# A change to a kernel

A Trainium2 kernel in raw Bass. Each change is traced through the code before it is run; then its result is given, and at the end why.

## The inputs

The reference program's inputs, by name, type and shape:

~~~text
x: float32 [4, 1024, 512]
ctx_768: float32 [4, 1024, 384]
L0_xattn_Wq: float32 [512, 1024]
L0_xattn_Wk: float32 [384, 1024]
L0_xattn_Wv: float32 [384, 1024]
L0_xattn_Wo: float32 [1024, 512]
L0_xattn_bo: float32 [512]
L0_xattn_gamma: float32 [512]
L0_xattn_beta: float32 [512]
L1_xattn_norm_w: float32 [512]
L1_xattn_wq: float32 [512, 512]
L1_xattn_wkv: float32 [384, 1024]
L1_xattn_wout: float32 [512, 512]
~~~

## The kernel

This version passes the check below.

~~~python
from contextlib import ExitStack
import numpy as np
import concourse.bass as bass
from concourse import mybir
F32 = mybir.dt.float32
F32R = mybir.dt.float32r
F16 = mybir.dt.float16
ALU = mybir.AluOpType
ACT = mybir.ActivationFunctionType
AX = mybir.AxisListType
B, S, D, DC = 4, 1024, 512, 384
P = 128
TT = S // P
HALF = 512
HT = HALF // P
XC, CC = D // P, DC // P
HEADS = 16
D0, D1 = 64, D // HEADS
G0, G1 = P // D0, P // D1
TURNS0, TURNS1 = HEADS // G0, HEADS // G1
KT = S // P
LN_EPS = RMS_EPS = 1e-5
L2_EPS = 1e-12
QK_SCALE = 64.0
RING = 8
BANKS = 3
C_RING = 2
TURN = [(b, l, p) for b in range(B) for l in (0, 1) for p in range((TURNS0, TURNS1)[l])]
N_TURNS = len(TURN)
HEADS_OF = [(G0, G1)[l] for _, l, _ in TURN]
WIDTH_OF = [(D0, D1)[l] for _, l, _ in TURN]
UNITS_OF = [g // 2 for g in HEADS_OF]
def first_turn(b, l):
    return TURN.index((b, l, 0))
class Entry:
    def __init__(self, kind, t, i=0):
        self.kind, self.t, self.i = kind, t, i
        self.full = self.act = self.dve = self.high = self.rope = None
        self.banks, self.before = (), ()
WORK = ("R", "T", "q", "k", "v", "kr", "qr", "kT", "qT", "den", "out", "ct", "xt")
ACT_FREES = ("T", "v", "den", "ct", "xt")
HIGHS = ("q", "k", "kT", "qT")
def E(kind, t, *which):
    return [Entry(kind, t, i) for i in (which or (0,))]
def rowmaxes(t, half):
    return [Entry("R", t, (half, n, qt)) for n in range(2) for qt in range(HT)]
def transposed(l, b, half, *cs):
    return [Entry("xt", (b, l), (c, half)) for c in cs]
def context(b, *ts):
    s = []
    for t in ts:
        s += E("ct", b, t)
        if b > 0 and t + C_RING < TT:
            s += E("load_c", b, t + C_RING)
    return s
class Step:
    def __init__(self, t, n, kts, late=False):
        self.t, self.n, self.kts, self.late = t, n, kts, late
        self.first, self.fill, self.rest = [], [], []
def layer0_fill(t):
    b, _, p = TURN[t]
    nx, ah, prev = t + 1, t + 2, t - 1
    s = [[] for _ in range(8)]
    if p > 0:
        s[0] += E("out", prev, 2)
        s[1] += E("out", prev, 3)
    if prev >= 0:
        s[0] += E("den", prev, 1)
        s[1] += E("recip", prev, 1)
        s[2] += E("norm_o", prev, 1)
    s[0] += E("T", t, 1)
    if p == 0:
        s[0] += E("k", nx, 1)
    if p < TURNS0 - 1:
        s[1] += E("q", nx, 1)
        s[2] += E("v", nx, 0)
        s[3] += E("v", nx, 1)
    else:
        s[0] += E("v", nx, 0)
        s[1] += E("v", nx, 1)
        s[3] += E("kT", nx, 0)
    if prev >= 0:
        s[2] += E("out", prev, 4)
        s[3] += E("out", prev, 5)
        s[4] += E("out", prev, 6)
        s[5] += E("out", prev, 7)
        if TURN[prev][1] == 1:
            s[5] += E("swap", b, 1)
    s[4] += E("den", t, 0)
    s[5] += E("recip", t, 0)
    s[6] += E("norm_o", t, 0)
    if p < TURNS0 - 1:
        s[4] += E("T", nx, 0)
        if p < TURNS0 - 2:
            s[5] += E("q", ah, 0)
            s[6] += E("k", ah, 0)
            s[7] += E("k", ah, 1)
        else:
            s[6] += E("kr", ah, 0)
            s[7] += E("kr", ah, 1)
        s[6] += E("out", t, 0)
        s[7] += E("out", t, 1)
    else:
        s[4] += E("kT", nx, 1)
        s[5] += E("kr", ah, 0)
        s[6] += E("out", t, 0, 1, 2, 3) + E("norm_a", (b, 1), 0) + E("norm_b", (b, 1), 0)
        s[7] += (E("den", t, 1) + E("kr", ah, 1) + transposed(1, b, 0, 0, 1, 2, 3) + E("qr", nx, 0) + E("v", ah, 0)
                 + E("recip", t, 1) + E("v", ah, 1) + E("norm_o", t, 1) + E("qT", nx, 0))
    return s
def layer1_fill(t):
    b, _, p = TURN[t]
    nx, ah, prev = t + 1, t + 2, t - 1
    last = b == B - 1
    s = [[] for _ in range(16)]
    if p == 0:
        s[0] += E("out", prev, 4, 5, 6, 7) + E("norm_a", (b, 1), 1)
        s[1] += E("norm_b", (b, 1), 1)
        s[2] += transposed(1, b, 1, 0, 1, 2, 3)
        if not last:
            s[2] += E("load_x", b + 1) + E("load_c", b + 1, *range(C_RING))
        s[3] += E("qr", t, 1)
        s[6] += E("qT", t, 1)
        s[7] += E("kT", nx, 0)
        s[8] += E("kT", nx, 1)
        s[9] += E("qr", nx, 0)
        s[10] += E("qr", nx, 1)
        s[14] += E("qT", nx, 0)
        s[15] += E("qT", nx, 1)
    else:
        s[0] += E("den", prev, 1)
        s[2] += E("recip", prev, 1)
        s[4] += E("norm_o", prev, 1)
    if p in (1, 2):
        s[1] += E("kr", nx, 0)
        s[2] += E("kr", nx, 1)
        s[3] += E("v", nx, 0)
        s[5] += E("kT", nx, 0)
        s[6] += E("kT", nx, 1)
        s[7] += E("v", nx, 1)
        s[9] += E("qr", nx, 0)
        s[10] += E("qr", nx, 1)
        s[14] += E("qT", nx, 0)
        s[15] += E("qT", nx, 1)
        if not last:
            s[5] += E("norm_a", (b + 1, 0), p - 1)
            s[6] += E("norm_b", (b + 1, 0), p - 1)
            if p == 2:
                for at, ts in ((8, (0,)), (11, (1, 2)), (12, (3,)), (13, (4,)), (14, (5,)), (15, (6, 7))):
                    s[at] += context(b + 1, *ts)
    if p == 3 and not last:
        s[1] += E("k", nx, 0)
        s[2] += E("k", nx, 1)
        s[3] += transposed(0, b + 1, 0, 0, 1, 2, 3)
        s[4] += E("q", nx, 0)
        s[5] += transposed(0, b + 1, 1, 0, 1)
        s[6] += transposed(0, b + 1, 1, 2, 3)
        s[7] += E("q", nx, 1)
        s[9] += E("v", nx, 0)
        s[10] += E("v", nx, 1)
        s[12] += E("T", nx, 0)
    if p > 0:
        for i in range(4):
            s[4 + i] += E("out", prev, 4 + i)
    s[8] += E("den", t, 0)
    s[10] += E("recip", t, 0)
    s[12] += E("norm_o", t, 0)
    for i in range(4):
        s[12 + i] += E("out", t, i)
    if p == 3 and not last:
        s[15] += E("swap", b + 1, 0) + E("k", ah, 0) + E("q", ah, 0)
    return s
def make_plan():
    first = Step(None, None, ())
    first.fill = (context(0, *range(TT)) + E("k", 0, 0, 1) + E("norm_a", (0, 0), 0) + E("norm_b", (0, 0), 0)
                  + transposed(0, 0, 0, 0, 1, 2, 3) + E("q", 0, 0) + E("norm_a", (0, 0), 1) + E("norm_b", (0, 0), 1)
                  + rowmaxes(0, 0) + transposed(0, 0, 1, 0, 1, 2, 3) + E("q", 0, 1) + E("T", 0, 0) + E("v", 0, 0, 1)
                  + rowmaxes(0, 1) + E("k", 1, 0) + E("q", 1, 0))
    first.late = True
    steps = [first]
    for t, (b, l, p) in enumerate(TURN):
        n_steps = 16 if l else 8
        fill = (layer0_fill, layer1_fill)[l](t)
        maxima, per_step = [], [0] * n_steps
        if t + 1 < N_TURNS and TURN[t + 1][1] == 0:
            maxima = rowmaxes(t + 1, 0) + rowmaxes(t + 1, 1)
            per_step = [0] * 5 + [1, 1, 1, 2, 1, 1, 1, 2, 2, 2, 2] if l else [2] * 8
        per = KT * 2 // n_steps
        for i in range(n_steps):
            k0 = i * per % KT
            st = Step(t, i * per // KT, tuple(range(k0, k0 + per)), l == 0 and p == TURNS0 - 1 and i == n_steps - 1)
            mine, maxima = maxima[:per_step[i]], maxima[per_step[i]:]
            st.first, st.rest = mine[:-1], mine[-1:]
            st.fill = fill[i]
            steps.append(st)
    end = Step(None, None, ())
    t = N_TURNS - 1
    end.fill = E("den", t, 1) + E("recip", t, 1) + E("norm_o", t, 1) + E("out", t, 4, 5, 6, 7)
    steps.append(end)
    def uses_weights(e, t):
        return e.kind in ("q", "k", "v", "kr", "qr") and e.t == t
    def uses_out(e, t):
        return e.kind == "out" and e.t == t
    for uses, load in ((uses_weights, "load_w"), (uses_out, "load_wo")):
        for t in range(N_TURNS - 2):
            st = [st for st in steps if any(uses(e, t) for e in st.fill)][-1]
            at = [n for n, e in enumerate(st.fill) if uses(e, t)][-1]
            st.fill.insert(at + 1, Entry(load, t + 2))
    return steps
PLAN = make_plan()
def in_order(st):
    return st.first + st.fill + st.rest
def number():
    items = {}
    last = [None] * BANKS
    n = {"full": 0, "act": 0, "dve": 0, "high": 0, "rope": 0}
    for st in PLAN:
        lasts = [e for e in st.fill if e.kind in WORK][-1:]
        for e in in_order(st):
            items[e.kind, e.t, e.i] = e
            if e.kind not in WORK:
                continue
            if e.kind == "R":
                e.banks = (0, 1)
            else:
                free = range(BANKS)
                if st.rest:
                    free = (2,) if e in lasts else (0, 1)
                e.banks = (min(free, key=lambda b: (last[b].full if last[b] else 0, b)),)
            e.before = list({last[b].full: last[b] for b in e.banks if last[b]}.values())
            for field, has in (("full", True), ("act", e.kind in ACT_FREES), ("dve", e.kind not in ACT_FREES),
                               ("high", e.kind in HIGHS), ("rope", e.kind in ("kr", "qr"))):
                if has:
                    n[field] += 1
            e.full = n["full"]
            if e.kind in ACT_FREES:
                e.act = n["act"]
            else:
                e.dve = n["dve"]
            if e.kind in HIGHS:
                e.high = n["high"]
            if e.kind in ("kr", "qr"):
                e.rope = n["rope"]
            for b in e.banks:
                last[b] = e
    return items
ITEM = number()
UNIT = [(t, n, kt, u) for t in range(N_TURNS) for n in range(2) for kt in range(KT) for u in range(UNITS_OF[t])]
UNIT_NO = {unit: i for i, unit in enumerate(UNIT)}
ADD_NO = {}
for unit in UNIT:
    if unit[2] > 0:
        ADD_NO[unit] = len(ADD_NO) + 1
def block_no(t, n, kt):
    return (2 * t + n) * KT + kt + 1
def half_no(t, n):
    return 2 * t + n + 1
def adds_after(t, n, kt, u):
    return ADD_NO[t, n, max(kt, 1), u]
def turn0_no(t):
    b, _, p = TURN[t]
    return b * TURNS0 + p
def norm_no(which, half):
    b, l = which
    return 4 * b + 2 * l + half + 1
def build(nc, rows, x, ctx_in, wq0, wk0, wv0, wo0, bo, gamma, beta, norm_w, wq1, wkv1, wout1,
          cos_t, sin_t, ident_t, out):
    kv1 = wkv1.rearrange("(c p) n -> p c n", p=P)
    WEIGHTS = ({"q": wq0.rearrange("(c p) n -> p c n", p=P), "k": wk0.rearrange("(c p) n -> p c n", p=P),
                "v": wv0.rearrange("(c p) n -> p c n", p=P), "o": wo0},
               {"q": wq1.rearrange("(c p) n -> p c n", p=P), "k": kv1[:, :, 0:D], "v": kv1[:, :, D:2 * D],
                "o": wout1})
    x_rows = x.rearrange("b (t p) d -> b p t d", p=P)
    c_rows = ctx_in.rearrange("b (t p) d -> b p t d", p=P)
    out_rows = out.rearrange("b (t p) d -> b p t d", p=P)
    def tokens(half):
        return slice(half * HALF, (half + 1) * HALF)
    def tile(t):
        return slice(t * P, (t + 1) * P)
    def tiles_of(half):
        return slice(half * HT, (half + 1) * HT)
    with ExitStack() as ctx:
        def sb(name, shape, dt=F32, scope=ctx):
            return scope.enter_context(nc.sbuf_tensor(name, shape, dt))
        def sem(name):
            return ctx.enter_context(nc.semaphore(name))
        ident = sb("ident", [P, P])
        ident_r = sb("ident_r", [P, P], F32R)
        ones_r = sb("ones_r", [P, P], F32R)
        ones = [sb("ones_scaled", [P, D0]), sb("ones_plain", [P, D1])]
        cos = sb("cos", [P, TT, D1])
        sin = sb("sin", [P, TT, D1])
        affine = sb("affine", [P, 3, XC])
        bo_all = sb("bo_all", [P, D])
        power = sb("power", [P, HT * G1])
        gate = sb("gate", [P, 2])
        stats = sb("stats", [P, TT, 6])
        mv = sb("mv", [P, TT, 2])
        mean_sq = sb("mean_sq", [P, TT])
        var_eps = sb("var_eps", [P, TT])
        rstd = sb("rstd", [P, TT])
        resid = sb("resid", [P, TT, D])
        stage = sb("stage", [P, TT, D])
        c_ring = sb("c_ring", [P, C_RING, DC])
        hT = sb("hT", [P, XC, S])
        cT = sb("cT", [P, CC, S])
        wq = [sb(f"wq{i}", [P, XC, P]) for i in range(2)]
        wk = [sb(f"wk{i}", [P, CC, P]) for i in range(2)]
        wv = [sb(f"wv{i}", [P, CC, P]) for i in range(2)]
        wo = [sb(f"wo{i}", [P, D]) for i in range(2)]
        v_tok = [sb(f"v_tok{i}", [P, KT, P]) for i in range(2)]
        probs = sb("probs", [P, RING, 2, HALF])
        acc = [sb(f"acc{n}", [P, G1, HALF]) for n in range(2)]
        o_sum = [sb(f"o_sum{n}", [P, HALF]) for n in range(2)]
        sums = sb("sums", [P, HALF])
        recip = sb("recip", [P, HALF])
        den_t = sb("den_t", [P, G1, HT])
        recip_t = sb("recip_t", [P, G1, HT])
        tile_max = sb("tile_max", [P, HT, G0, 2])
        neg_max = sb("neg_max", [P, HT, P], F32R)
        shift = [sb(f"shift{i}", [P, S], F32R) for i in range(2)]
        raw = [sb(f"raw_{n}", [P, TT, G1, D1]) for n in ("k", "q")]
        turned = [sb(f"turned{i}", [P, HT, G1, D1]) for i in range(2)]
        squares = [sb(f"squares{i}", [P, HT * G1, D1]) for i in range(2)]
        sumsq = [sb(f"sumsq{i}", [P, HT * G1]) for i in range(2)]
        inv = [sb(f"inv{i}", [P, HT * G1]) for i in range(2)]
        high, low = {}, {}
        for i in range(2):
            with ExitStack() as scope:
                for n in ("k", "q"):
                    high[0, n, i] = sb(f"{n}_high{i}", [P, S], F32R, scope)
                    low[0, n, i] = sb(f"{n}_low{i}", [P, S], F32R, scope)
            with ExitStack() as scope:
                for n in ("k", "q"):
                    high[1, n, i] = sb(f"{n}1_high{i}", [P, S], F16, scope)
                    low[1, n, i] = sb(f"{n}1_low{i}", [P, S], F16, scope)
            room = sb(f"operands{i}", [P, 4, S])
        scores = ctx.enter_context(nc.psum_tensor("scores", [P, 4, HALF], F32))
        o_acc = ctx.enter_context(nc.psum_tensor("o_acc", [P, HALF], F32))
        work = ctx.enter_context(nc.psum_tensor("work", [P, BANKS, HALF], F32))
        first_c = (probs[:, 0:3, :, :].rearrange("p r a n -> p (r a n)").rearrange("p (t d) -> p t d", d=DC))
        ident_in = sem("ident_in")
        affine_in = sem("affine_in")
        bias_in = sem("bias_in")
        tables_in = sem("tables_in")
        consts_ok = sem("consts_ok")
        power_ok = sem("power_ok")
        x_in = [sem(f"x_in{i}") for i in range(2)]
        c_in = [sem(f"c_in{i}") for i in range(C_RING)]
        resid_in = [sem(f"resid_in{i}") for i in range(2)]
        stored = [sem(f"stored{i}") for i in range(2)]
        w_in = [sem(f"w_in{i}") for i in range(2)]
        wo_in = [sem(f"wo_in{i}") for i in range(2)]
        bias_ok = sem("bias_ok")
        bn_ok = sem("bn_ok")
        aggr_ok = sem("aggr_ok")
        mean_sq_step = sem("mean_sq_step")
        var_ok = sem("var_ok")
        rstd_ok = sem("rstd_ok")
        xn_ok = sem("xn_ok")
        work_full = sem("work_full")
        act_freed = sem("act_freed")
        dve_freed = sem("dve_freed")
        high_ok = sem("high_ok")
        neg_max_ok = sem("neg_max_ok")
        scores_ok = sem("scores_ok")
        exp_ok = sem("exp_ok")
        add_ok = sem("add_ok")
        av_ok = sem("av_ok")
        o_copied = sem("o_copied")
        o_norm_ok = sem("o_norm_ok")
        den_out = sem("den_out")
        den_in = sem("den_in")
        recip_ok = sem("recip_ok")
        recip_out = sem("recip_out")
        recip_in = sem("recip_in")
        squares_ok = sem("squares_ok")
        sum_step = sem("sum_step")
        sumsq_ok = sem("sumsq_ok")
        turn_step = sem("turn_step")
        scaled_ok = sem("scaled_ok")
        block = ctx.enter_context(nc.Block())
        def unit_slot(t, n, kt, u):
            return UNIT_NO[t, n, kt, u] % RING
        def unit_banks(t, n, kt, u):
            first = 2 * (UNIT_NO[t, n, kt, u] % 2)
            return slice(first, first + 2)
        def wait_freed(eng, e):
            if e.act is not None:
                eng.wait_ge(act_freed, e.act)
            else:
                eng.wait_ge(dve_freed, e.dve)
        def context_tile(b, t):
            if b == 0:
                return first_c[:, t, :], c_in[t * C_RING // TT], 16
            return c_ring[:, t % C_RING, :], c_in[t % C_RING], 16 * ((b - 1) * TT // C_RING + t // C_RING + 2)
        def run(rowmax, scored, blocks, entry):
            for at, st in enumerate(PLAN):
                after = PLAN[at + 1] if at + 1 < len(PLAN) else None
                if after is not None and not st.late:
                    for kt in after.kts:
                        scored(after.t, after.n, kt)
                for e in st.first:
                    rowmax(e)
                for kt in st.kts:
                    blocks(st.t, st.n, kt)
                for e in st.fill:
                    if e.kind == "R":
                        rowmax(e)
                    else:
                        entry(e)
                for e in st.rest:
                    rowmax(e)
                if after is not None and st.late:
                    for kt in after.kts:
                        scored(after.t, after.n, kt)
        @block.sync
        def _(sp):
            def load_weights(t):
                b, l, p = TURN[t]
                if t >= 2:
                    sp.wait_ge(work_full, max(e.full for e in ITEM.values()
                                              if e.t == t - 2 and e.kind in ("q", "k", "v", "kr", "qr")))
                for name, dst in (("k", wk), ("q", wq), ("v", wv)):
                    sp.dma_start(dst[t % 2][:, :, :], WEIGHTS[l][name][:, :, p * P:(p + 1) * P]).then_inc(w_in[t % 2], 16)
            def load_out(t):
                b, l, p = TURN[t]
                if t >= 2:
                    sp.wait_ge(work_full, ITEM["out", t - 2, TT - 1].full)
                sp.dma_start(wo[t % 2][:, :], WEIGHTS[l]["o"][p * P:(p + 1) * P, :]).then_inc(wo_in[t % 2], 16)
            def load_x(b):
                for half in range(2):
                    if b > 0:
                        sp.wait_ge(work_full, ITEM["xt", (b - 1, 1), (XC - 1, half)].full)
                    sp.dma_start(stage[:, tiles_of(half), :], x_rows[b, :, tiles_of(half), :]).then_inc(x_in[half], 16)
            def load_context(b, t):
                if t >= C_RING:
                    sp.wait_ge(work_full, ITEM["ct", b, t - C_RING].full)
                elif b > 1:
                    sp.wait_ge(work_full, ITEM["ct", b - 1, TT - C_RING + t].full)
                dst, done, _ = context_tile(b, t)
                sp.dma_start(dst, c_rows[b, :, t, :]).then_inc(done, 16)
            def load_resid(b, half):
                sp.dma_start(resid[:, tiles_of(half), :], x_rows[b, :, tiles_of(half), :]).then_inc(resid_in[half], 16)
            def store(b, half):
                sp.wait_ge(dve_freed, ITEM["out", first_turn(b, 1) + TURNS1 - 1, half * HT + HT - 1].dve)
                sp.dma_start(out_rows[b, :, tiles_of(half), :], resid[:, tiles_of(half), :]).then_inc(stored[half], 16)
            def send_sums(t, n):
                g, d, no = HEADS_OF[t], WIDTH_OF[t], half_no(t, n)
                sp.wait_ge(act_freed, ITEM["den", t, n].act)
                sp.dma_start(rows[0, 0:g, tokens(n)], sums[0:(g - 1) * d + 1:d, :]).then_inc(den_out, 16)
                sp.wait_ge(den_out, 16 * no)
                sp.wait_ge(recip_ok, no - 1)
                with nc.allow_non_contiguous_dma("runs of four sums"):
                    sp.dma_start(den_t[:, 0:g, :], rows[0, 0:g, tokens(n)].rearrange("h (p j) -> p h j", j=HT)).then_inc(den_in, 16)
            def send_recips(t, n):
                g, no = HEADS_OF[t], half_no(t, n)
                sp.wait_ge(recip_ok, no)
                with nc.allow_non_contiguous_dma("runs of four reciprocals"):
                    sp.dma_start(rows[1, 0:g, tokens(n)].rearrange("h (p j) -> p h j", j=HT), recip_t[:, 0:g, :]).then_inc(recip_out, 16)
                sp.wait_ge(recip_out, 16 * no)
                sp.wait_ge(o_norm_ok, no - 1)
                for h in range(G1):
                    row = h * g // G1
                    sp.dma_start(recip[h * D1:(h + 1) * D1, :], rows[1, row:row + 1, tokens(n)].to_broadcast([D1, HALF])).then_inc(recip_in, 16)
            def entry(e):
                if e.kind == "den":
                    send_sums(e.t, e.i)
                elif e.kind == "recip":
                    send_recips(e.t, e.i)
                elif e.kind == "load_w":
                    load_weights(e.t)
                elif e.kind == "load_wo":
                    load_out(e.t)
                elif e.kind == "load_c":
                    load_context(e.t, e.i)
                elif e.kind == "load_x":
                    load_x(e.t)
                elif e.kind == "swap":
                    store(e.t - 1, e.i)
                    sp.wait_ge(stored[e.i], 16 * e.t)
                    load_resid(e.t, e.i)
            sp.dma_start(ident[:, :], ident_t).then_inc(ident_in, 16)
            for i in range(C_RING):
                ts = slice(i * TT // C_RING, (i + 1) * TT // C_RING)
                sp.dma_start(first_c[:, ts, :], c_rows[0, :, ts, :]).then_inc(c_in[i], 16)
            load_weights(0)
            load_x(0)
            with nc.allow_non_contiguous_dma("small constants, once"):
                for n, v in enumerate((gamma, beta, norm_w)):
                    sp.dma_start(affine[:, n, :], v.rearrange("(c p) -> p c", p=P)).then_inc(affine_in, 16)
            load_weights(1)
            for half in range(2):
                load_resid(0, half)
            with nc.allow_non_contiguous_dma("small constants, once"):
                sp.dma_start(bo_all[:, :], bo.rearrange("(a n) -> a n", a=1).to_broadcast([P, D])).then_inc(bias_in, 16)
                sp.dma_start(cos[:, :, :], cos_t.rearrange("(t p) d -> p t d", p=P)).then_inc(tables_in, 16)
                sp.dma_start(sin[:, :, :], sin_t.rearrange("(t p) d -> p t d", p=P)).then_inc(tables_in, 16)
            load_out(0)
            load_out(1)
            run(lambda e: None, lambda t, n, kt: None, lambda t, n, kt: None, entry)
            for half in range(2):
                store(B - 1, half)
            for half in range(2):
                sp.wait_ge(stored[half], 16 * B)
        @block.tensor
        def _(pe):
            def claim(e):
                for before in e.before:
                    wait_freed(pe, before)
            def rowmax(e):
                half, n, qt = e.i
                claim(e)
                pe.wait_ge(high_ok, ITEM["k", e.t, n].high)
                pe.wait_ge(high_ok, ITEM["q", e.t, half].high)
                par = e.t % 2
                for h in range(G0):
                    r = slice(h * D0, (h + 1) * D0)
                    mm = pe.matmul(work[:, h, :], high[0, "q", par][r, tile(half * HT + qt)], high[0, "k", par][r, tokens(n)],
                                   start=True, stop=True)
                mm.then_inc(work_full, 1)
            def scored(t, n, kt):
                par, l = t % 2, TURN[t][1]
                if kt == 0:
                    if l == 0:
                        wait_freed(pe, ITEM["k", t, 0])
                        wait_freed(pe, ITEM["q", t, n])
                        wait_freed(pe, ITEM["T", t, n])
                    else:
                        wait_freed(pe, ITEM["kT", t, 0])
                        wait_freed(pe, ITEM["qT", t, n])
                if kt == KT // 2:
                    wait_freed(pe, ITEM["k" if l == 0 else "kT", t, 1])
                kh, kl, qh, ql = high[l, "k", par], low[l, "k", par], high[l, "q", par], low[l, "q", par]
                units = [UNIT_NO[t, n, kt, u] for u in range(UNITS_OF[t])]
                if units[-1] >= 2:
                    pe.wait_ge(exp_ok, units[-1] - 1)
                first = 2 * (units[0] % 2)
                g, d = HEADS_OF[t], WIDTH_OF[t]
                if l == 0:
                    products = ((kh, qh), (kl, qh), (kh, ql), (None, shift[par]))
                else:
                    products = ((kh, qh), (kl, qh), (kh, ql), (kl, ql))
                for i, (kk, qq) in enumerate(products):
                    for h in range(g):
                        r = slice(h * d, (h + 1) * d)
                        k_rows = ones_r[r, :] if kk is None else kk[r, tile(kt)]
                        mm = pe.matmul(scores[:, first + h, :], k_rows, qq[r, tokens(n)], start=(i == 0), stop=(i == len(products) - 1))
                        if i == len(products) - 1 and h % 2 == 1:
                            mm.then_inc(scores_ok, 1)
            def attend(t, n, kt):
                par, g, d = t % 2, HEADS_OF[t], WIDTH_OF[t]
                if kt == 0 and half_no(t, n) > 1:
                    pe.wait_ge(o_copied, half_no(t, n) - 1)
                if n == 0 and kt in (0, KT // 2):
                    wait_freed(pe, ITEM["v", t, 2 * kt // KT])
                pe.wait_ge(exp_ok, UNIT_NO[t, n, kt, UNITS_OF[t] - 1] + 1)
                for h in range(g):
                    mm = pe.matmul(o_acc[h * d:(h + 1) * d, :], v_tok[par][:, kt, h * d:(h + 1) * d],
                                   probs[:, unit_slot(t, n, kt, h // 2), h % 2, :], start=(kt == 0), stop=(kt == KT - 1))
                mm.then_inc(av_ok, 1)
            def entry(e):
                if e.kind not in WORK:
                    return
                claim(e)
                par = e.t % 2 if e.kind not in ("ct", "xt") else None
                w = work[:, e.banks[0], :]
                if e.kind in ("q", "k", "v", "qr", "kr"):
                    pe.wait_ge(w_in[par], 48 * (e.t // 2 + 1))
                    b, l, p = TURN[e.t]
                    if p == 0:
                        if e.kind in ("k", "v"):
                            wait_freed(pe, ITEM["ct", b, HT * e.i + HT - 1])
                        elif e.kind in ("q", "qr"):
                            wait_freed(pe, ITEM["xt", (b, l), (XC - 1, e.i)])
                    wt = {"k": wk, "q": wq, "v": wv}[e.kind[0]][par]
                    src, n_c = (hT, XC) if e.kind[0] == "q" else (cT, CC)
                    if e.kind in ("q", "k"):
                        for c in range(n_c):
                            mm = pe.matmul(w, wt[:, c, :], src[:, c, tokens(e.i)], start=(c == 0), stop=(c == n_c - 1))
                    else:
                        for j in range(HT):
                            for c in range(n_c):
                                mm = pe.matmul(w[:, tile(j)], src[:, c, tile(HT * e.i + j)], wt[:, c, :], start=(c == 0), stop=(c == n_c - 1))
                elif e.kind == "T":
                    pe.wait_ge(neg_max_ok, 2 * turn0_no(e.t) + e.i + 1)
                    for j in range(HT):
                        mm = pe.matmul(w[:, tile(j)], neg_max[:, j, :], ident_r[:, :], start=True, stop=True)
                elif e.kind in ("kT", "qT"):
                    which = "kq".index(e.kind[0])
                    pe.wait_ge(scaled_ok, ITEM[e.kind[0] + "r", e.t, e.i].rope)
                    for j in range(HT):
                        mm = pe.transpose(w[:, tile(j)], raw[which][:, HT * e.i + j, :, :].rearrange("p h d -> p (h d)"), ident[:, :])
                elif e.kind == "den":
                    g, d = HEADS_OF[e.t], WIDTH_OF[e.t]
                    pe.wait_ge(add_ok, ADD_NO[e.t, e.i, KT - 1, UNITS_OF[e.t] - 1])
                    for h in range(g):
                        mm = pe.matmul(w[h * d:(h + 1) * d, :], ones[TURN[e.t][1]][:, 0:d], acc[e.i][:, h, :], start=True, stop=True)
                elif e.kind == "out":
                    n = e.i // HT
                    if e.i % HT == 0:
                        pe.wait_ge(o_norm_ok, half_no(e.t, n))
                        pe.wait_ge(wo_in[par], 16 * (e.t // 2 + 1))
                    mm = pe.matmul(w, o_sum[n][:, tile(e.i % HT)], wo[par][:, :], start=True, stop=True)
                elif e.kind == "ct":
                    src, done, value = context_tile(e.t, e.i)
                    pe.wait_ge(done, value)
                    for c in range(CC):
                        mm = pe.transpose(w[:, tile(c)], src[:, tile(c)], ident[:, :])
                elif e.kind == "xt":
                    c, half = e.i
                    pe.wait_ge(xn_ok, norm_no(e.t, half))
                    for j in range(HT):
                        mm = pe.transpose(w[:, tile(j)], stage[:, HT * half + j, tile(c)], ident[:, :])
                mm.then_inc(work_full, 1)
            pe.wait_ge(ident_in, 16)
            pe.wait_ge(consts_ok, 1)
            run(rowmax, scored, attend, entry)
        @block.scalar
        def _(act):
            def scored(t, n, kt):
                for u in range(UNITS_OF[t]):
                    no = UNIT_NO[t, n, kt, u]
                    if no >= RING:
                        before = UNIT[no - RING]
                        act.wait_ge(av_ok, block_no(*before[:3]))
                        act.wait_ge(add_ok, adds_after(*before))
                    act.wait_ge(scores_ok, no + 1)
                    act.activation(probs[:, no % RING, :, :], scores[:, unit_banks(t, n, kt, u), :], ACT.Exp,
                                   scale=(1.0, float(D1) ** 0.5 / QK_SCALE ** 2)[TURN[t][1]]).then_inc(exp_ok, 1)
            def attended(t, n, kt):
                if kt == KT - 1:
                    act.wait_ge(av_ok, block_no(t, n, kt))
                    act.activation(o_sum[n][:, :], o_acc[:, :], ACT.Copy).then_inc(o_copied, 1)
            def entry(e):
                if e.kind not in WORK or e.kind == "out":
                    return
                w = work[:, e.banks[0], :]
                par = e.t % 2 if e.kind not in ("ct", "xt") else None
                if e.kind in HIGHS:
                    act.wait_ge(work_full, e.full)
                    act.activation(high[TURN[e.t][1], e.kind[0], par][:, tokens(e.i)], w, ACT.Copy).then_inc(high_ok, 1)
                elif e.kind == "T":
                    act.wait_ge(work_full, e.full)
                    act.activation(shift[par][:, tokens(e.i)], w, ACT.Copy).then_inc(act_freed, 1)
                elif e.kind == "v":
                    act.wait_ge(work_full, e.full)
                    act.activation(v_tok[par][:, tiles_of(e.i), :].rearrange("p t d -> p (t d)"), w, ACT.Copy).then_inc(act_freed, 1)
                elif e.kind in ("kr", "qr"):
                    if e.rope > 2:
                        act.wait_ge(sumsq_ok, e.rope - 2)
                    act.wait_ge(work_full, e.full)
                    act.activation(squares[e.rope % 2][:, :, :].rearrange("p a d -> p (a d)"), w, ACT.Square).then_inc(squares_ok, 1)
                elif e.kind == "den":
                    if half_no(e.t, e.i) > 1:
                        act.wait_ge(den_out, 16 * (half_no(e.t, e.i) - 1))
                    act.wait_ge(work_full, e.full)
                    act.activation(sums[:, :], w, ACT.Copy).then_inc(act_freed, 1)
                elif e.kind == "ct":
                    act.wait_ge(work_full, e.full)
                    act.activation(cT[:, :, tile(e.i)], w[:, 0:DC].rearrange("p (c j) -> p c j", j=P), ACT.Copy).then_inc(act_freed, 1)
                elif e.kind == "xt":
                    c, half = e.i
                    scale, bias = ((affine[:, 0, c:c + 1], affine[:, 1, c:c + 1]), (affine[:, 2, c:c + 1], 0.0))[e.t[1]]
                    act.wait_ge(work_full, e.full)
                    act.activation(hT[:, c, tokens(half)], w, ACT.Identity, scale=scale, bias=bias).then_inc(act_freed, 1)
            act.wait_ge(affine_in, 16 * 3)
            run(lambda e: None, scored, attended, entry)
        @block.vector
        def _(dve):
            def rowmax(e):
                half, n, qt = e.i
                if (n, qt) == (0, 0) and (e.t, half) != (0, 0):
                    dve.wait_ge(neg_max_ok, 2 * turn0_no(e.t) + half)
                dve.wait_ge(work_full, e.full)
                dve.tensor_reduce(tile_max[:, qt, :, n:n + 1], work[:, 0:G0, :], AX.X, ALU.max, negate=True).then_inc(dve_freed, 1)
                if (n, qt) == (1, HT - 1):
                    dve.wait_ge(dve_freed, e.dve)
                    dve.tensor_reduce(neg_max[:, :, 0:D0 + 1:D0], tile_max[:, :, :, :], AX.X, ALU.min).then_inc(neg_max_ok, 1)
            def added(t, n, kt):
                if kt == 0:
                    return
                if kt == 1 and t > 0:
                    dve.wait_ge(work_full, ITEM["den", t - 1, n].full)
                for u in range(UNITS_OF[t]):
                    heads = slice(2 * u, 2 * u + 2)
                    dve.wait_ge(exp_ok, UNIT_NO[t, n, kt, u] + 1)
                    if kt == 1:
                        before = probs[:, unit_slot(t, n, 0, u), :, :]
                    else:
                        before = acc[n][:, heads, :]
                        dve.wait_ge(add_ok, ADD_NO[t, n, kt - 1, u])
                    dve.tensor_tensor(acc[n][:, heads, :], before, probs[:, unit_slot(t, n, kt, u), :, :], ALU.add).then_inc(add_ok, 1)
            def normalize_sums(t, n):
                dve.wait_ge(recip_in, 16 * G1 * half_no(t, n))
                dve.wait_ge(o_copied, half_no(t, n))
                dve.tensor_tensor(o_sum[n][:, :], o_sum[n][:, :], recip[:, :], ALU.mult).then_inc(o_norm_ok, 1)
            def row_stats(which, half):
                b, l = which
                no = norm_no(which, half)
                src = (stage, resid)[l]
                if l == 0:
                    dve.wait_ge(x_in[half], 16 * (b + 1))
                else:
                    dve.wait_ge(dve_freed, ITEM["out", first_turn(b, 1) - 1, half * HT + HT - 1].dve)
                for t in range(half * HT, half * HT + HT):
                    v = dve.bn_stats(stats[:, t, :], src[:, t, :])
                v.then_inc(bn_ok, 1)
                dve.wait_ge(bn_ok, no)
                dve.memset(gate[:, 0:1], 0.0)
                for t in range(half * HT, half * HT + HT):
                    v = dve.bn_aggr(mv[:, t, :], stats[:, t, :])
                v.then_inc(aggr_ok, 1)
                dve.wait_ge(aggr_ok, no)
                ts = tiles_of(half)
                if l == 0:
                    dve.tensor_scalar(var_eps[:, ts], mv[:, ts, 1], LN_EPS, None, ALU.add).then_inc(var_ok, 1)
                else:
                    step = 2 * (2 * b + half)
                    dve.tensor_tensor(mean_sq[:, ts], mv[:, ts, 0], mv[:, ts, 0], ALU.mult).then_inc(mean_sq_step, 1)
                    dve.wait_ge(mean_sq_step, step + 1)
                    dve.tensor_tensor(mean_sq[:, ts], mean_sq[:, ts], mv[:, ts, 1], ALU.add).then_inc(mean_sq_step, 1)
                    dve.wait_ge(mean_sq_step, step + 2)
                    dve.tensor_scalar(var_eps[:, ts], mean_sq[:, ts], RMS_EPS, None, ALU.add).then_inc(var_ok, 1)
            def row_norm(which, half):
                b, l = which
                if l == 1:
                    dve.wait_ge(work_full, ITEM["xt", (b, 0), (XC - 1, half)].full)
                dve.wait_ge(rstd_ok, norm_no(which, half))
                for t in range(half * HT, half * HT + HT):
                    if l == 0:
                        v = dve.tensor_scalar(stage[:, t, :], stage[:, t, :], mv[:, t, 0:1], rstd[:, t:t + 1], ALU.subtract, ALU.mult)
                    else:
                        v = dve.tensor_scalar(stage[:, t, :], resid[:, t, :], rstd[:, t:t + 1], None, ALU.mult)
                v.then_inc(xn_ok, 1)
            def rotate(e, w):
                which, no = "kq".index(e.kind[0]), e.rope
                ts, mid = tiles_of(e.i), D1 // 2
                w = w.rearrange("p (t h d) -> p t h d", t=HT, h=G1)
                c4 = cos[:, ts, :].unsqueeze(2).broadcast_to([P, HT, G1, D1])
                s4 = sin[:, ts, :].unsqueeze(2).broadcast_to([P, HT, G1, D1])
                dve.wait_ge(squares_ok, no)
                dve.tensor_tensor(raw[which][:, ts, :, :], w, c4, ALU.mult)
                if no > 2:
                    dve.wait_ge(scaled_ok, no - 2)
                dve.tensor_tensor(turned[no % 2][:, :, :, 0:mid], w[:, :, :, mid:D1], s4[:, :, :, 0:mid], ALU.mult)
                dve.tensor_tensor(turned[no % 2][:, :, :, mid:D1], w[:, :, :, 0:mid], s4[:, :, :, mid:D1], ALU.mult).then_inc(dve_freed, 1)
                dve.tensor_reduce(sumsq[no % 2][:, :], squares[no % 2][:, :, :], AX.X, ALU.add).then_inc(sum_step, 1)
                dve.wait_ge(sum_step, no)
                dve.tensor_scalar(sumsq[no % 2][:, :], sumsq[no % 2][:, :], L2_EPS ** 2, QK_SCALE ** -2, ALU.max, ALU.mult).then_inc(sumsq_ok, 1)
            def entry(e):
                w = work[:, e.banks[0], :] if e.banks else None
                if e.kind in HIGHS:
                    l, n, par = TURN[e.t][1], e.kind[0], e.t % 2
                    hi = high[l, n, par][:, tokens(e.i)]
                    dve.wait_ge(work_full, e.full)
                    dve.wait_ge(high_ok, e.high)
                    dve.tensor_tensor(low[l, n, par][:, tokens(e.i)], w, hi.bitcast(F32) if l == 0 else hi, ALU.subtract).then_inc(dve_freed, 1)
                elif e.kind in ("kr", "qr"):
                    rotate(e, w)
                elif e.kind == "out":
                    n = e.i // HT
                    if e.i % HT == 0:
                        b, l, p = TURN[e.t]
                        if (l, p) == (0, 0):
                            dve.wait_ge(bias_ok, 2 * b + n + 1)
                    dve.wait_ge(work_full, e.full)
                    dve.tensor_tensor(resid[:, e.i, :], w, resid[:, e.i, :], ALU.add).then_inc(dve_freed, 1)
                elif e.kind == "norm_o":
                    normalize_sums(e.t, e.i)
                elif e.kind == "recip":
                    g, no = HEADS_OF[e.t], half_no(e.t, e.i)
                    dve.wait_ge(den_in, 16 * no)
                    if no > 1:
                        dve.wait_ge(recip_out, 16 * (no - 1))
                    dve.reciprocal(recip_t[:, 0:g, :], den_t[:, 0:g, :]).then_inc(recip_ok, 1)
                elif e.kind == "norm_a":
                    row_stats(e.t, e.i)
                elif e.kind == "norm_b":
                    row_norm(e.t, e.i)
            dve.memset(ones[0][:, :], float(D0) ** 0.5)
            dve.memset(ones[1][:, :], 1.0)
            dve.memset(ones_r[:, :].bitcast(F32), 1.0)
            dve.memset(neg_max[:, :, :].bitcast(F32), 0.0)
            dve.wait_ge(ident_in, 16)
            dve.tensor_copy(ident_r[:, :], ident[:, :]).then_inc(consts_ok, 1)
            dve.wait_ge(tables_in, 16 * 2)
            run(rowmax, lambda t, n, kt: None, added, entry)
        @block.gpsimd
        def _(pool):
            def finish_rotation(e):
                which, no, ts = "kq".index(e.kind[0]), e.rope, tiles_of(e.i)
                vec = raw[which][:, ts, :, :]
                pool.wait_ge(sumsq_ok, no)
                pool.tensor_tensor(inv[no % 2][:, :], sumsq[no % 2][:, :], power[:, :], ALU.pow).then_inc(turn_step, 1)
                pool.wait_ge(dve_freed, e.dve)
                pool.tensor_tensor(vec, vec, turned[no % 2][:, :, :, :], ALU.add).then_inc(turn_step, 1)
                pool.wait_ge(turn_step, 2 * no)
                vec = vec.rearrange("p t h d -> p (t h) d")
                pool.tensor_tensor(vec, vec, inv[no % 2][:, :].unsqueeze(2).broadcast_to([P, HT * G1, D1]), ALU.mult).then_inc(scaled_ok, 1)
            def add_bias(b, half):
                ts = tiles_of(half)
                pool.wait_ge(resid_in[half], 16 * (b + 1))
                pool.tensor_tensor(resid[:, ts, :], resid[:, ts, :], bo_all[:, :].unsqueeze(1).broadcast_to([P, HT, D]), ALU.add).then_inc(bias_ok, 1)
            def entry(e):
                if e.kind in ("kr", "qr"):
                    finish_rotation(e)
                elif e.kind == "norm_a":
                    ts = tiles_of(e.i)
                    pool.wait_ge(var_ok, norm_no(e.t, e.i))
                    pool.tensor_tensor(rstd[:, ts], var_eps[:, ts], power[:, 0:HT], ALU.pow).then_inc(rstd_ok, 1)
                elif e.kind == "norm_b" and e.t == (0, 0):
                    add_bias(0, e.i)
                elif e.kind == "swap":
                    add_bias(e.t, e.i)
            pool.memset(power[:, :], -0.5).then_inc(power_ok, 1)
            pool.wait_ge(power_ok, 1)
            pool.wait_ge(bias_in, 16)
            run(lambda e: None, lambda t, n, kt: None, lambda t, n, kt: None, entry)
_INS = ['x', 'ctx_768', 'L0_xattn_Wq', 'L0_xattn_Wk', 'L0_xattn_Wv', 'L0_xattn_Wo', 'L0_xattn_bo', 'L0_xattn_gamma',
        'L0_xattn_beta', 'L1_xattn_norm_w', 'L1_xattn_wq', 'L1_xattn_wkv', 'L1_xattn_wout']
_OUTS = [((B, S, D), 'float32')]
def rope_tables():
    inv_freq = 1.0 / 10000.0 ** (np.arange(0, D1, 2, dtype=np.float32) / D1)
    freqs = np.einsum('i,j->ij', np.arange(S, dtype=np.float32), inv_freq)
    emb = np.concatenate([freqs, freqs], axis=-1)
    sign = np.where(np.arange(D1) < D1 // 2, -1.0, 1.0)
    return np.cos(emb).astype(np.float32), (np.sin(emb) * sign).astype(np.float32)
def kernel(**inputs):
    import numpy as _np
    import concourse.bacc as _bacc
    from concourse import mybir as _mybir
    from concourse.bass_utils import run_bass_kernel_spmd as _run
    nc = _bacc.Bacc("TRN2", target_bir_lowering=False, num_devices=1)
    arrays, args = {}, []
    given = {name: _np.ascontiguousarray(inputs[name]) for name in _INS}
    given["cos"], given["sin"] = rope_tables()
    given["ident"] = _np.eye(P, dtype=_np.float32)
    for name, a in given.items():
        arrays[f"in_{name}_dram"] = a
        args.append(nc.dram_tensor(f"in_{name}_dram", a.shape, _mybir.dt.from_np(a.dtype), kind="ExternalInput").ap())
    for i, (shape, dtype) in enumerate(_OUTS):
        dt = _mybir.dt.from_np(_np.dtype(dtype))
        args.append(nc.dram_tensor(f"out_{i}_dram", shape, dt, kind="ExternalOutput").ap())
    rows = nc.dram_tensor("rows_dram", (2, G1, S), _mybir.dt.float32, kind="Internal").ap()
    build(nc, rows, *args)
    r = _run(nc, [arrays], core_ids=[0])
    got = tuple(r.results[0][f"out_{i}_dram"] for i in range(len(_OUTS)))
    return got[0]
~~~

## The check

Each version is built for the chip and then run in the instruction-level simulator with its race detector on. The run must end, and the outputs must be finite and agree with the reference within bounds. A version can fail by a data race, a semaphore race, a deadlock, NaN or inf, wrong values, a read of memory that it has not written, or a refusal by the build. The simulator fills memory that was never written with NaN and refuses most reads of bytes that still belong to an earlier tile.

## Change 1, to the kernel above

~~~diff
--- before.py
+++ after.py
@@ -37,8 +37,8 @@
         self.kind, self.t, self.i = kind, t, i
         self.full = self.act = self.dve = self.high = self.rope = None
         self.banks, self.before = (), ()
-WORK = ("R", "T", "q", "k", "v", "kr", "qr", "kT", "qT", "den", "out", "ct", "xt")
-ACT_FREES = ("T", "v", "den", "ct", "xt")
+WORK = ("R", "q", "k", "v", "kr", "qr", "kT", "qT", "den", "out", "ct", "xt")
+ACT_FREES = ("v", "den", "ct", "xt")
 HIGHS = ("q", "k", "kT", "qT")
 def E(kind, t, *which):
     return [Entry(kind, t, i) for i in (which or (0,))]
@@ -278,13 +278,13 @@
         return slice(t * P, (t + 1) * P)
     def tiles_of(half):
         return slice(half * HT, (half + 1) * HT)
+    shift_rows = nc.dram_tensor("shift_rows_dram", (G0, S), F32, kind="Internal").ap()
     with ExitStack() as ctx:
         def sb(name, shape, dt=F32, scope=ctx):
             return scope.enter_context(nc.sbuf_tensor(name, shape, dt))
         def sem(name):
             return ctx.enter_context(nc.semaphore(name))
         ident = sb("ident", [P, P])
-        ident_r = sb("ident_r", [P, P], F32R)
         ones_r = sb("ones_r", [P, P], F32R)
         ones = [sb("ones_scaled", [P, D0]), sb("ones_plain", [P, D1])]
         cos = sb("cos", [P, TT, D1])
@@ -315,8 +315,8 @@
         recip = sb("recip", [P, HALF])
         den_t = sb("den_t", [P, G1, HT])
         recip_t = sb("recip_t", [P, G1, HT])
-        tile_max = sb("tile_max", [P, HT, G0, 2])
-        neg_max = sb("neg_max", [P, HT, P], F32R)
+        tile_max = sb("tile_max", [P, G0, HT, 2])
+        neg_max = sb("neg_max", [P, G0, HT], F32R)
         shift = [sb(f"shift{i}", [P, S], F32R) for i in range(2)]
         raw = [sb(f"raw_{n}", [P, TT, G1, D1]) for n in ("k", "q")]
         turned = [sb(f"turned{i}", [P, HT, G1, D1]) for i in range(2)]
@@ -362,6 +362,8 @@
         dve_freed = sem("dve_freed")
         high_ok = sem("high_ok")
         neg_max_ok = sem("neg_max_ok")
+        shift_out = sem("shift_out")
+        shift_in = sem("shift_in")
         scores_ok = sem("scores_ok")
         exp_ok = sem("exp_ok")
         add_ok = sem("add_ok")
@@ -462,8 +464,17 @@
                 for h in range(G1):
                     row = h * g // G1
                     sp.dma_start(recip[h * D1:(h + 1) * D1, :], rows[1, row:row + 1, tokens(n)].to_broadcast([D1, HALF])).then_inc(recip_in, 16)
+            def send_shift(t, half):
+                no = 2 * turn0_no(t) + half + 1
+                sp.wait_ge(neg_max_ok, no)
+                with nc.allow_non_contiguous_dma("runs of four maxima"):
+                    sp.dma_start(shift_rows[:, tokens(half)].rearrange("h (p j) -> p h j", j=HT), neg_max[:, :, :].bitcast(F32)).then_inc(shift_out, 16)
+                sp.wait_ge(shift_out, 16 * no)
+                sp.dma_start(shift[t % 2][0:D0 + 1:D0, tokens(half)].bitcast(F32), shift_rows[:, tokens(half)]).then_inc(shift_in, 16)
             def entry(e):
-                if e.kind == "den":
+                if e.kind == "T":
+                    send_shift(e.t, e.i)
+                elif e.kind == "den":
                     send_sums(e.t, e.i)
                 elif e.kind == "recip":
                     send_recips(e.t, e.i)
@@ -515,7 +526,7 @@
                 par = e.t % 2
                 for h in range(G0):
                     r = slice(h * D0, (h + 1) * D0)
-                    mm = pe.matmul(work[:, h, :], high[0, "q", par][r, tile(half * HT + qt)], high[0, "k", par][r, tokens(n)],
+                    mm = pe.matmul(work[:, h, :], high[0, "q", par][r, half * HALF + qt:(half + 1) * HALF:HT], high[0, "k", par][r, tokens(n)],
                                    start=True, stop=True)
                 mm.then_inc(work_full, 1)
             def scored(t, n, kt):
@@ -524,7 +535,7 @@
                     if l == 0:
                         wait_freed(pe, ITEM["k", t, 0])
                         wait_freed(pe, ITEM["q", t, n])
-                        wait_freed(pe, ITEM["T", t, n])
+                        pe.wait_ge(shift_in, 16 * (2 * turn0_no(t) + n + 1))
                     else:
                         wait_freed(pe, ITEM["kT", t, 0])
                         wait_freed(pe, ITEM["qT", t, n])
@@ -581,10 +592,6 @@
                         for j in range(HT):
                             for c in range(n_c):
                                 mm = pe.matmul(w[:, tile(j)], src[:, c, tile(HT * e.i + j)], wt[:, c, :], start=(c == 0), stop=(c == n_c - 1))
-                elif e.kind == "T":
-                    pe.wait_ge(neg_max_ok, 2 * turn0_no(e.t) + e.i + 1)
-                    for j in range(HT):
-                        mm = pe.matmul(w[:, tile(j)], neg_max[:, j, :], ident_r[:, :], start=True, stop=True)
                 elif e.kind in ("kT", "qT"):
                     which = "kq".index(e.kind[0])
                     pe.wait_ge(scaled_ok, ITEM[e.kind[0] + "r", e.t, e.i].rope)
@@ -639,9 +646,6 @@
                 if e.kind in HIGHS:
                     act.wait_ge(work_full, e.full)
                     act.activation(high[TURN[e.t][1], e.kind[0], par][:, tokens(e.i)], w, ACT.Copy).then_inc(high_ok, 1)
-                elif e.kind == "T":
-                    act.wait_ge(work_full, e.full)
-                    act.activation(shift[par][:, tokens(e.i)], w, ACT.Copy).then_inc(act_freed, 1)
                 elif e.kind == "v":
                     act.wait_ge(work_full, e.full)
                     act.activation(v_tok[par][:, tiles_of(e.i), :].rearrange("p t d -> p (t d)"), w, ACT.Copy).then_inc(act_freed, 1)
@@ -672,10 +676,13 @@
                 if (n, qt) == (0, 0) and (e.t, half) != (0, 0):
                     dve.wait_ge(neg_max_ok, 2 * turn0_no(e.t) + half)
                 dve.wait_ge(work_full, e.full)
-                dve.tensor_reduce(tile_max[:, qt, :, n:n + 1], work[:, 0:G0, :], AX.X, ALU.max, negate=True).then_inc(dve_freed, 1)
+                dve.tensor_reduce(tile_max[:, :, qt, n:n + 1], work[:, 0:G0, :], AX.X, ALU.max, negate=True).then_inc(dve_freed, 1)
                 if (n, qt) == (1, HT - 1):
                     dve.wait_ge(dve_freed, e.dve)
-                    dve.tensor_reduce(neg_max[:, :, 0:D0 + 1:D0], tile_max[:, :, :, :], AX.X, ALU.min).then_inc(neg_max_ok, 1)
+                    no = 2 * turn0_no(e.t) + half
+                    if no > 0:
+                        dve.wait_ge(shift_out, 16 * no)
+                    dve.tensor_reduce(neg_max[:, :, :], tile_max[:, :, :, :], AX.X, ALU.min).then_inc(neg_max_ok, 1)
             def added(t, n, kt):
                 if kt == 0:
                     return
@@ -780,9 +787,9 @@
             dve.memset(ones[0][:, :], float(D0) ** 0.5)
             dve.memset(ones[1][:, :], 1.0)
             dve.memset(ones_r[:, :].bitcast(F32), 1.0)
-            dve.memset(neg_max[:, :, :].bitcast(F32), 0.0)
-            dve.wait_ge(ident_in, 16)
-            dve.tensor_copy(ident_r[:, :], ident[:, :]).then_inc(consts_ok, 1)
+            for i in range(2):
+                v = dve.memset(shift[i][:, :].bitcast(F32), 0.0)
+            v.then_inc(consts_ok, 1)
             dve.wait_ge(tables_in, 16 * 2)
             run(rowmax, lambda t, n, kt: None, added, entry)
         @block.gpsimd
~~~

### Trace

1. Hunks in order.
- `WORK` and `ACT_FREES` lose "T": the bank choice and the `full`/`act` counts from `number()` shift.
- DRAM tensor `shift_rows` [2, 1024] is added; `ident_r` goes.
- `tile_max` becomes [P, 2, 4, 2]; `neg_max` becomes [P, 2, 4].
- Semaphores `shift_out` and `shift_in` are added.
- SP gains `send_shift`: neg_max to DRAM, then DRAM to partitions 0 and 64 of `shift`.
- `rowmax` on PE takes q tokens with step 4.
- `scored` waits on `shift_in` instead of T's act count.
- The T branches on PE and ACT go.
- DVE reduces into the new layouts and waits `shift_out`.
- The preamble zeroes `shift[0]` and `shift[1]`, and the `ident_in` wait goes.

2. Index check. For half 1, qt 3 the slice is `515:1024:4`, 128 columns, so partition p holds token 512+4p+3. `tile_max[:, :, qt, n:n+1]` is [128, 2, 1] from `work[:, 0:G0, :]`. The final reduce takes [128, 2, 4, 2] to [128, 2, 4], reducing n. `"h (p j) -> p h j"` with j=4 puts `neg_max[p, h, j]` at row h, token half*512+4p+j. This agrees with the slice, so the values land on their own tokens.

3. Do the ones matmuls still see one value per head? `shift[t % 2][0:D0 + 1:D0, tokens(half)]` selects partitions 0 and 64, the first row of each head's 64-row group. The other 126 rows are zero from the memsets, which precede `consts_ok`; PE waits for that before anything. SP's first write follows `neg_max_ok` 1, a DVE increment behind the memsets in that strict-FIFO engine. No unwritten row is read.

4. Legality. The first DMA moves runs of 4 floats under `allow_non_contiguous_dma`. Both sides of the second are [2, 512] with the partition step in dim 0, as the Trainium skill's SBUF page wants for operands. The dtypes are F32 on both sides, so no cast arises on SP. The bits in `neg_max` came from an F32R output. PE's stationary operand has a free step of 4 elements, aligned. `ident_r` has no remaining user, and PE waits `ident_in` for `ident` itself. `neg_max` shrinks, so space is not in question.

5. Banks. "T" entries now get no `full`, `act` or banks. Are any of these still requested? `scored` dropped `wait_freed(pe, ITEM["T", t, n])`; PE and ACT return on kinds outside `WORK`; DVE's `w` becomes None and no branch matches. `lasts` is recomputed over the reduced list, so with `st.rest` the last work entry still gets bank 2 and the others 0 or 1. `before` is recomputed consistently for claims.

6. Reuse of `neg_max` and `tile_max`. For no=1 DVE waits `shift_out` 16 before overwriting `neg_max`, and SP itself waits `16 * no` before issuing another `shift_out` DMA, so that count is unambiguous. `tile_max` is rewritten only after `neg_max_ok` at `2*turn0+half`, unchanged. Both are ordered.

7. Could turn 2's write into `shift[0]` meet turn 0's reads? Turn 2's maxima are issued on PE during turn 1, after all turn 0 scores. Matmuls complete in program order, so `work_full` of the last R covers those reads, then DVE, then `neg_max_ok`, then SP. Ordered. Layer 0 returns after 12 turns per batch, an even number, with wide distance.

8. Deadlock. In turn 0, DVE needs `shift_out` 16 at the end of `rowmaxes(0, 1)`; SP reaches T(0,0) just before it, needing only `neg_max_ok` 1. In a middle layer-0 turn, T(nx,0) is in step 4 behind den(t,0), and PE wants it at the head of step 7; T(t,1) is in step 0 and is wanted at the head of step 3. From layer 1, maxima counts accumulate to 8 at step 11 and 16 at step 15; T(nx,0) is in step 12 and PE wants it at the head of step 15. SP's waits in between concern earlier entries. No cycle appears.

9. `shift_in` counts. PE waits `16 * (2 * turn0_no(t) + n + 1)`; SP never waits on `shift_in`. Can DMA no+1 be in flight before PE has passed its wait for no? In a middle turn, scored(nx,0,0) stands at the head of step 7 and the last R of (nx, half 1) is in that step's `rest`. PE therefore passes wait 2k+1 before the R whose maximum permits the next send. Likewise scored(t,1,0) at the head of step 3 precedes the last R of (t+1, half 0) in step 3's `rest`. At the layer-1 exit, scored at the head of step 15 precedes the final R in its `rest`. These are ordered.

10. The first step has a different order. `first.late = True`, so scored(0,0,0) comes after the whole fill, which contains `rowmaxes(0, 0)`, T(0,0), v, and all of `rowmaxes(0, 1)`. Hence `neg_max_ok` 2 does not depend on PE passing `shift_in` 16.
 SP: T(0,0) waits `neg_max_ok` 1, issues out 1, waits `shift_out` 16, issues in 1 (tokens 0..511). Next is load_w for turn 2, waiting on work_full of turn 0's weight uses, at latest v(0,1). Then T(0,1) in step 0 of turn 0 waits `neg_max_ok` 2, issues out 2, waits `shift_out` 32, issues in 2 (tokens 512..1023).

11. Does anything close that gap? DVE's wait before the second reduce is `shift_out` 16, which is the outgoing copy, not in 1. `shift_out` 32 counts the outgoing copies, not in 1. The DMA page of the Trainium skill says completion is not FIFO per issuing engine, and that two flying DMAs sharing one semaphore can let a wait pass early. So PE's `pe.wait_ge(shift_in, 16)` for scored(0,0,0) can be met by increments of in 2 as well as of in 1. No wait on `shift_in` orders the two.

12. Comparison with the other shared counts: `recip_in` is protected by SP's `o_norm_ok, no - 1`, `den_in` by `recip_ok, no - 1`, and `w_in` by `work_full` of the consumer. `tables_in` and `affine_in` are awaited only at their totals. `shift_in` alone, at its first pair, lacks such a link. The related DRAM reuse, out for (1,0) against in for (0,0), rests on that same ambiguous wait.

13. Weighing: indices, zero rows, operand rules, banks and progress all hold up. The remaining fault is the `shift_in` wait at 16 in turn 0, met by either of two unordered DMA increments. The forecast is a semaphore race reported by the detector, with values probably right.

Verdict before the run: it fails with a semaphore race (chance of passing: 14 in 100).

### Result

The version failed with a semaphore race.

~~~text
SemaphoreRace: SP (I-84) increments semaphore 131:shift_in from 16 to 32 and is not ordered after PE (I-2182)'s wait for it >= 16, which can be met by SP (I-76) (incremented it to 16) and also by this update: on hardware the wait may pass after either.
~~~

## Trying a fix

Step 11 found it: SP (I-76) and SP (I-84) are the turn 0 sends, and either can meet PE (I-2182)'s wait for `shift_in` >= 16. The second send must follow the first one's completion; a wait on SP supplies this for every pair.

~~~diff
--- before.py
+++ after.py
@@ -467,4 +467,5 @@
             def send_shift(t, half):
                 no = 2 * turn0_no(t) + half + 1
+                sp.wait_ge(shift_in, 16 * (no - 1))
                 sp.wait_ge(neg_max_ok, no)
                 with nc.allow_non_contiguous_dma("runs of four maxima"):
~~~

Each increment of `shift_in` now follows all earlier ones, so a wait for 16 counts only the first send. The rewrite of `shift_rows` is covered too. SP waits only on DMAs it has already issued, so no cycle arises, and no count changes. The remaining risk is a fault later in the run that the first report hid, such as a value error in the new layouts; the traced indices speak against that. Chance of passing: 88 in 100.

The patched version passed the check.

The pass bears out the cause and confirms that the added wait cures the fault; the patched version was not run on a chip. "The second send must follow the first one's completion" is too strong: following PE's wait would also do. Standing before both copies, the line gives up any overlap of an outgoing copy with the previous incoming one. No other place needs mending.

## Why change 1 failed

For a wait for at least a count, a later increment is safe when it is ordered after the wait, or after the increments that the wait counted. In the kernel before the change PE waited on ACT's copy of T through `wait_freed`, so no DMA count stood there.

With two partitions k is 2, so each incoming copy posts 14 at once.

The trace in hindsight. The forecast was right, and by the reported cause. Steps 10 and 11 decided it: step 10 saw that the late first step frees `neg_max_ok` 2 from PE's wait for `shift_in`, and step 11 that no wait on `shift_in` stands between the two sends. Step 4's citation is loose: the rule it cites is for compute operands, whose dim 0 must step exactly one row, while this DMA steps 64 partitions in dim 0.

Step 9's orders recount correctly, so among consecutive sends only the first pair lacked an order. Step 8's counts of 8 at step 11 and 16 at step 15 also hold.

The patched version's pass shows that its progress, indices, zero rows and operands satisfy the check. Step 12 is false on the DRAM reuse. PE's wait for `shift_in` >= 32 in `scored(0, 1, 0)` can be met only by both turn 0 sends, and it stands before the last R of (1, half 0). Out for (1,0) waits for the `neg_max_ok` 3 that follows that R, so the reuse was ordered without the wait for 16.

To carry over. When an on-chip handoff is replaced by DMAs that count on one semaphore, with a wait for each, check for each consecutive pair, the late prologue included, that the second DMA is issued only after the first has completed or after the consumer has passed its wait for the first; either order is enough. A wait on another DMA's semaphore need not give that order; here the check did not take `shift_out` 32 for it.
